# A change to a kernel

A Trainium2 kernel in raw Bass. Each change is traced through the code before it is run; then its result is given, and at the end why.

## The inputs

From the reference program:

~~~python
kernel_name = 'mk_gnn_preln_d4_gnn_r8_15e052'
~~~

The reference program's inputs, by name, type and shape:

~~~text
x: float32 [6250, 128]
src: int32 [100000]
dst: int32 [100000]
L0_gnn_W_neigh: float32 [128, 128]
L0_gnn_b_neigh: float32 [128]
L0_gnn_W_edge: float32 [128, 256]
L0_gnn_b_edge: float32 [128]
L0_gnn_W_lin: float32 [128, 256]
L0_gnn_b_lin: float32 [128]
L1_gnn_Wq: float32 [2, 128, 128]
L1_gnn_bq: float32 [2, 128]
L1_gnn_Wk: float32 [2, 128, 128]
L1_gnn_bk: float32 [2, 128]
L1_gnn_Wv: float32 [2, 128, 128]
L1_gnn_bv: float32 [2, 128]
L1_gnn_Wo: float32 [2, 128, 128]
L1_gnn_bo: float32 [2, 128]
L1_gnn_Wpos: float32 [2, 128, 128]
L1_gnn_bpos: float32 [2, 128]
L1_gnn_Wdeg: float32 [2, 1, 128]
L1_gnn_bdeg: float32 [2, 128]
L1_gnn_ln1_g: float32 [2, 128]
L1_gnn_ln1_b: float32 [2, 128]
L1_gnn_ln2_g: float32 [2, 128]
L1_gnn_ln2_b: float32 [2, 128]
L1_gnn_W1: float32 [2, 128, 512]
L1_gnn_b1: float32 [2, 512]
L1_gnn_W2: float32 [2, 512, 128]
L1_gnn_b2: float32 [2, 128]
L2_gnn_weight: float32 [128, 128]
L2_gnn_bias: float32 [128]
L3_gnn_W1: float32 [128, 128]
L3_gnn_b1: float32 [128]
L3_gnn_W2: float32 [128, 64]
L3_gnn_b2: float32 [64]
L3_gnn_Wd: float32 [64, 128]
L3_gnn_bd: float32 [128]
~~~

## The kernel

This version passes the check below. Parts that the changes do not touch are left out, as marked.

~~~python
import concourse.bass as bass
# ... lines 2 to 7 stand in the diff
AX = mybir.AxisListType
P = 128
N, E, D = 6250, 100000, 128
HEADS, HD, FF, DZ = 8, 16, 512, 64
NT = -(-N // P)
LAST = N - (NT - 1) * P
TG = 7
NG = NT // TG
assert NG * TG == NT
# ... lines 17 to 36 stand in the diff
class Events(dict):
    pass
def wait(eng, s, what, value, slot=None):
    if isinstance(value, int) and value <= 0:
        return
    eng.wait_ge(s[what] if slot is None else s[what][slot], value + s.base[what])
def gated(eng, passed):
    eng.sem_inc(passed)
class Chain:
    def __init__(self, eng, sem, per, base=0):
        self.eng, self.sem, self.per, self.base = eng, sem, per, base
    def turn(self, g):
        self.start, self.k = g * self.per + self.base, 0
    def link(self, ins):
        self.k += 1
        ins.then_inc(self.sem, 1)
        self.eng.wait_ge(self.sem, self.start + self.k)
    def end(self):
        assert self.k == self.per, (self.base, self.k, self.per)
def build(nc, a, out, debug=None):
    with ExitStack() as ctx:
        def sb(name, shape, dt=F32):
            return ctx.enter_context(nc.sbuf_tensor(name, shape, dt))
        def sem(name):
            return ctx.enter_context(nc.semaphore(name))
# ... lines 62 to 68 stand in the diff
        ACC = sb("ACC", [P, NT * AW])
# ... lines 70 to 84 stand in the diff
        WF2 = sb("WF2", [P, FF // P, D])
        B1T = sb("B1T", [P, FF // P])
        BL1 = sb("BL1", [P, 10, D])
        BIAS = sb("BIAS", [P, 5, D])
        COLUMNS = sb("COLUMNS", [P, 6])
        NODE = sb("NODE", [P, 8, NT])
        OUTD, IND, DEGN, RO, RI, DI, TMPN, MASK = (NODE[:, i, :] for i in range(8))
        ST = sb("ST", [P, TG, 6])
        MV = sb("MV", [P, TG, 2])
        RSTD = sb("RSTD", [P, TG])
        SD = sb("SD", [P, TG])
        EPS = sb("EPS", [P, 1])
        CT = sb("CT", [P, 2, TG])
# ... lines 98 to 105 left out
        M = SCR[:, 5120:5120 + 2 * S4 * L1W].rearrange("p (r s w) -> p r s w", r=2, s=S4)
# ... lines 107 to 110 left out
        XN = tmp(0).rearrange("p (t d) -> p t d", t=TG)
        XP = tmp(1).rearrange("p (t d) -> p t d", t=TG)
# ... lines 113 to 116 left out
        XB = ACC[:, NT * L1W:NT * L1W + TG * D].rearrange("p (t d) -> p t d", t=TG)
        XG = ACC[:, NT * L1W + TG * D:NT * L1W + 2 * TG * D].rearrange("p (t d) -> p t d", t=TG)
# ... lines 119 to 143 stand in the diff
        def end_phase(eng, key):
            n = phase[key] = phase.get(key, 0) + 1
# ... lines 146 to 159 left out
        column = {n: COLUMNS[:, i:i + 1] for i, n in enumerate(L1COLUMNS + ["b31", "b32"])}
# ... lines 161 to 167 left out
            return s.unsqueeze(3).broadcast_to([P, s.shape[1], HEADS, HD])
        def heads(ap):
# ... lines 170 to 182 stand in the diff
        once = ("oh", "tr", "oht", "exp", "prod", "att", "ex", "msg", "agg")
        names = dict(oh="onehot_built", tr="onehot_transposed", oht="onehot_t_copied",
                     exp="rows_expanded", prod="products_ready", red="products_reduced", att="scores_ready",
                     ex="exp_ready", msg="messages_ready", agg="edges_summed", acc="sums_added")
        sems = {k: sem(v) for k, v in names.items()}
        sems["staged"] = [sem(f"indices_staged{u}") for u in range(4)]
        sems["gath"] = [sem(f"gathered{u}") for u in range(4)]
# ... lines 190 to 197 left out
        ps, base = {}, dict.fromkeys(list(sems), 0)
# ... lines 199 to 208 left out
        meaning = dict(mv="variance_ready", sd="deviation_ready", h="h_ready", t="transposed", tc="transposed_copied", mm="product_ready", hp="table_rows",
# ... lines 210 to 213 left out
                       at="aggregate_transposed", atc="aggregate_t_copied", o="projected", hid="hidden_ready",
# ... lines 215 to 231 left out
        deg_step, deg_sum, deg_tot = sem("deg_step"), sem("deg_sum"), sem("deg_tot")
        out_done = sem("out_done")
        dD_pre = [sem(f"bias_step{l}") for l in range(2)]
        root_in, root_out = sem("root_operand_ready"), sem("root_ready")
        ind_step = sem("indegree_step")
# ... lines 237 to 248 left out
        def step_tiles(eng, o, gi):
            _, tiles = nc.values_load_multi_w_load_instructions(
                TILE[o][0:1, bass.ds(gi * S4, S4)], engines=(eng.engine,), min_val=0, max_val=NT - 1,
                skip_runtime_bounds_check_because="a count of the NT buckets that start by the step, less one")
            return tiles
        TABLE = {"diff": (tab_h, D), "att0": (tab_kv, 2 * D), "att1": (tab_kv, 2 * D), "conv": (tab_h, D),
                 "gcn1": (tab_h, D), "gcn2": (tab_z, DZ)}
        @block.sync
# ... lines 257 to 272 stand in the diff
                with sp.Fori(0, NG) as g:
                    wait(sp, s, ready, g + 1)
                    sp.dma_start(view[:, bass.ds(g * TG, TG), :], src).then_inc(s["st"], 16)
                    wait(sp, s, "st", (g + 1) * 16)
                    sp.sem_inc(s["free"])
            def load_l1(l):
                for n in L1MATS:
                    sp.dma_start(l1mat[n], a[n][l]).then_inc(w_l1, 16)
                for n in L1ROWS:
                    v = a[n][l, 0] if n == "Wdeg" else a[n][l]
                    sp.dma_start(row[n], v.partition_broadcast(P)).then_inc(w_l1, 16)
                for n in L1COLUMNS:
                    sp.dma_start(column[n], a[n][l].rearrange("(k one) -> k one", one=1)).then_inc(w_l1, 16)
                sp.dma_start(WF1[:, :], a["W1"][l]).then_inc(w_l1, 16)
                sp.dma_start(WF2[:, :, :], a["W2"][l].rearrange("(c k) d -> k c d", k=P)).then_inc(w_l1, 16)
                sp.dma_start(B1T[:, :], a["b1t"][l]).then_inc(w_l1, 16)
# ... lines 289 to 300 stand in the diff
                    for u in range(4):
                        load(it, u, False)
# ... lines 303 to 323 stand in the diff
                end_phase(sp, "sp")
                if l == 0:
# ... lines 326 to 336 left out
            sp.dma_start(out[(NT - 1) * P:N, :], X[0:LAST, NT - 1, :]).then_inc(out_done, 16)
            sp.wait_ge(out_done, 32)
        @block.gpsimd
        def _(pool):
            n = [0]
            def step(ins):
                n[0] += 1
                ins.then_inc(const_step, 1)
                pool.wait_ge(const_step, n[0])
            nc.gpsimd.memset(IDENT[:, :], 0.0)
# ... lines 347 to 353 stand in the diff
                                allow_small_or_imprecise_dtypes=True))
            step(nc.gpsimd.iota(IOTAS, [[1, STEPS]], base=0, channel_multiplier=0,
                                allow_small_or_imprecise_dtypes=True))
            step(nc.gpsimd.affine_select(out=IDENT[:, :], in_=IDENT[:, :], compare_op=ALU.not_equal, fill=1.0,
                                         base=0, pattern=[[-1, P]], channel_multiplier=1))
            step(nc.gpsimd.affine_select(out=BEFORE, in_=BEFORE, compare_op=ALU.is_gt, fill=0.0,
                                         base=0, pattern=[[1, P]], channel_multiplier=-1))
            nc.gpsimd.affine_select(out=MASK, in_=MASK, compare_op=ALU.is_gt, fill=0.0,
                                    base=N, pattern=[[-P, NT]], channel_multiplier=-1).then_inc(const_ready, 1)
            pool.wait_ge(list_cleared, 32)
# ... lines 364 to 414 stand in the diff
                    gated(pool, passed)
                    for q in range(PB // S4):
                        if not (first and u == 0):
                            wait(pool, s, freed, b * (PB // S4) + (q - 3))
                            gated(pool, passed)
# ... lines 420 to 445 stand in the diff
                end_phase(pool, "pool")
            gathers("conv", 1)
# ... lines 448 to 450 left out
            gathers("gcn2", 1)
            end_phase(pool, "pool")
# ... lines 453 to 470 stand in the diff
                if sig is not None:
                    ins.then_inc(sig, 1)
            def products(dst, pairs, sig):
                for j in range(TG):
                    for k, (t, w) in enumerate(pairs):
                        ins = nc.tensor.matmul(dst[:, j, :], t(j), w, start=k == 0, stop=k == len(pairs) - 1)
                if sig is not None:
# ... lines 478 to 491 stand in the diff
                w = {"att": L1W, "diff": D}.get(kind, TABLE[name][1])
                G = Gn
                def transpose(it, u):
                    gi = it * 4 + u
                    wait(pe, s, "oh", gi + 1)
                    wait(pe, s, "oht", gi - 1)
                    for j in range(S4):
                        ins = nc.tensor.transpose(R[0][:, (u % 2) * 512 + j * P:(u % 2) * 512 + (j + 1) * P],
                                                  OH[:, u % 4, j, :], IDENT[:, :])
                    ins.then_inc(s["tr"], 1)
                def expand(it, u):
                    gi = it * 4 + u
                    tiles = step_tiles(pe, o, gi)
                    wait(pe, s, "oht", gi + 1)
                    wait(pe, s, "att", gi - 1)
                    for j in range(S4):
                        ins = nc.tensor.matmul(R[1][:, (u % 2) * 512 + j * P:(u % 2) * 512 + (j + 1) * P],
                                               OHT[:, u % 2, j, :], Qf[:, bass.ds(tiles[j] * D, D)],
                                               start=True, stop=True)
                    ins.then_inc(s["exp"], 1)
                def summed(it, u):
# ... lines 513 to 519 left out
                    for j in range(S4):
                        oh = OH[:, u % 4, j, :]
                        at = j * 512 if kind == "diff" else u % 2 * 1024 + j * 256
                        dst = SUMS[:, at:at + w]
                        if kind == "att":
                            ins = nc.tensor.matmul(dst, oh, M[:, u % 2, j, :], start=True, stop=True)
                        else:
                            ins = nc.tensor.matmul(dst, oh, G[:, u, j, 0:w], start=True, stop=True)
                        if kind == "diff":
                            ins = nc.tensor.matmul(SUMS[:, at + D:at + AW], oh, M[:, u % 2, j, 0:D + 1],
# ... lines 530 to 698 left out
        def _(act):
# ... lines 700 to 705 left out
            def copied(dst, src, s, ready, done, g, k=P, how=ACT.Copy, **operands):
                wait(act, s, ready, g + 1)
                nc.scalar.activation(dst[0:k, :], src[0:k, 0:TG * D], how, **operands).then_inc(s[done], 1)
            def deviation(s, n):
                wait(act, s, "mv", n + 1)
                nc.scalar.activation(SD[:, :], MV[:, :, 1], ACT.Sqrt, bias=EPS[:, 0:1]).then_inc(s["sd"], 1)
# ... lines 712 to 717 stand in the diff
                copied(T1, R[0], dA, "t", "tc", g)
            end_phase(act, "act")
            def edge_pass(name):
                s, kind = ps[name], kind_of(name)
                def copy(it, u):
# ... lines 723 to 725 left out
                    nc.scalar.activation(OHT[:, u % 2, :, :].rearrange("p s w -> p (s w)"),
                                         R[0][:, (u % 2) * 512:(u % 2) * 512 + 512], ACT.Copy).then_inc(s["oht"], 1)
# ... lines 728 to 760 left out
            for l in range(2):
# ... lines 762 to 787 left out
                def gelu(g, *cs):
                    half = TG * P // 2
# ... lines 790 to 834 left out
        def _(dve):
            V = nc.vector
            def copied(dst, src):
# ... lines 838 to 927 stand in the diff
                    ins = V.bn_stats(ST[:, j, :], src(j))
                c.link(ins)
                gated(dve, passed)
                for j in range(TG):
                    ins = V.bn_aggr(MV[:, j, :], ST[:, j, :])
                ins.then_inc(s["mv"], 1)
                wait(dve, s, "sd", n + 1)
                c.link(V.reciprocal(RSTD[:, :], SD[:, :]))
                for j in range(TG):
                    ins = V.tensor_scalar(dst[:, j, :], src(j), MV[:, j, 0:1], RSTD[:, j:j + 1],
# ... lines 938 to 942 left out
            def turn_of(t, g):
                return t[:, bass.ds(g * TG, TG), :]
            def tile_in(t, g):
                return lambda j: t[:, bass.ds(g * TG + j, 1), :].rearrange("p t d -> p (t d)")
# ... lines 947 to 953 stand in the diff
                c.turn(g)
                layer_norm(c, dA, g, tile_in(X, g), XN)
                signal(V.tensor_scalar(XN[:, :, :], XN[:, :, :], 0.0, None, ALU.max), dA, "h", g)
                c.link(copied(turn_of(Y, g), XN[:, :, :]))
                wait(dve, dA, "mm", g + 1)
                wait(dve, dA, "free", g + 1)
# ... lines 960 to 971 stand in the diff
            def edge_pass(name, o):
                s, kind = ps[name], kind_of(name)
                w = {"att": L1W, "diff": AW}.get(kind, TABLE[name][1])
                G = Gw if kind == "att" else Gn
# ... lines 976 to 980 left out
                def add(it, u, tiles, j):
# ... lines 982 to 984 left out
                    wait(dve, s, "acc", gi * S4 + j)
                    at = j * 512 if kind == "diff" else u % 2 * 1024 + j * 256
                    dst = ACC[:, bass.ds(tiles[j] * w, w)]
                    V.tensor_tensor(dst, dst, SUMS[:, at:at + w], ALU.add).then_inc(s["acc"], 1)
                def body(it, u):
# ... lines 990 to 992 left out
                    tiles = None
                    if not (isinstance(gi, int) and gi == 0):
                        tiles = step_tiles(dve, o, before[0] * 4 + before[1])
                    def sums(*js):
# ... lines 997 to 1037 left out
                tiles = step_tiles(dve, o, GROUPS - 1)
# ... lines 1039 to 1079 left out
            for l in range(2):
# ... lines 1081 to 1096 left out
                def placed(g):
# ... lines 1098 to 1101 left out
                    for j in range(TG):
                        ins = V.scalar_tensor_tensor(XP[:, j, :], row["Wdeg"], CT[:, 0, j:j + 1], XP[:, j, :],
# ... lines 1104 to 1131 left out
                    projected(g)
                placed(NG - 1)
# ... lines 1134 to 1141 stand in the diff
                    c.turn(0)
                    c.link(V.tensor_copy(IND, accv[L1W][:, :, D + HEADS]))
# ... lines 1144 to 1290 left out
~~~

## The check

Each version is built for the chip and then run in the instruction-level simulator with its race detector on. The run must end, and the outputs must be finite and agree with the reference within bounds. A version can fail by a data race, a semaphore race, a deadlock, NaN or inf, wrong values, a read of memory that it has not written, or a refusal by the build. The simulator fills memory that was never written with NaN and refuses most reads of bytes that still belong to an earlier tile.

## Change 1, to the kernel above

~~~diff
--- before.py
+++ after.py
@@ -2,6 +2,8 @@
 from concourse import mybir
 from contextlib import ExitStack
 F32 = mybir.dt.float32
+F16 = mybir.dt.float16
+U16 = mybir.dt.uint16
 I32 = mybir.dt.int32
 ALU = mybir.AluOpType
 ACT = mybir.ActivationFunctionType
@@ -17,20 +19,21 @@
 SB = 28
 EC = -(-E // (P * 2 * SB)) * 2 * SB
 EFULL, EREST = E // EC, E % EC
-RB = 7
-assert NT % RB == 0
-PARTS = (0, 2, 7, EC // (2 * SB))
-EARLY = 14
 S4 = 4
 PB = 16
 STEPS = -(-((E - NT) // P + NT) // (2 * PB)) * 2 * PB
 GROUPS = STEPS // S4
 GTURNS = STEPS // PB // 4
-TURNS = [EC // (2 * SB), (EC - EARLY * (GTURNS - 1)) // (2 * SB)]
-assert TURNS[1] * 2 * SB + EARLY * (GTURNS - 1) == EC
+COLS = [EC, STEPS]
+SENT = [280, 280]
+RING = 8
+HALF = RING // 2
+assert all(n % (2 * SB) == 0 and (c - n) % RING == 0 for c, n in zip(COLS, SENT))
+VALID = 1 << 20
+LOW = 10
 AW = 2 * D + 1
 L1W = D + HEADS + 1
-OUT_OF_RANGE = 1 << 20
+UNPLACED = float(1 << 27)
 ENGINES = 5
 CHAIN = {"a": 5, "b": 10, "d0": 3, "e0": 4, "d1": 3, "e1": 4, "f": 4, "g": 0, "h": 0}
 TAIL = {"d0": 7, "e0": 2, "d1": 7, "e1": 6, "f": 1, "g": 1, "h": 1}
@@ -62,7 +65,7 @@
         tab_h = nc.dram_tensor("tab_h", (NT * P, D), F32, kind="Internal").ap()
         tab_kv = nc.dram_tensor("tab_kv", (NT * P, 2 * D), F32, kind="Internal").ap()
         tab_z = nc.dram_tensor("tab_z", (NT * P, DZ), F32, kind="Internal").ap()
-        lists = [nc.dram_tensor(f"list{o}", (P * STEPS, 2), I32, kind="Internal").ap() for o in range(2)]
+        lists = [nc.dram_tensor(f"list{o}", (P * STEPS, 1), I32, kind="Internal").ap() for o in range(2)]
         X = sb("X", [P, NT, D])
         Y = sb("Y", [P, NT, D])
         Q = sb("Q", [P, NT, D])
@@ -70,15 +73,15 @@
         accv = {w: ACC[:, 0:NT * w].rearrange("p (t w) -> p t w", w=w) for w in (AW, L1W, D, DZ)}
         LO = [sb(f"LO{o}", [P, STEPS]) for o in range(2)]
         TILE = [sb(f"TILE{o}", [1, STEPS], I32) for o in range(2)]
-        RECS = sb("RECS", [P, 3, EC], I32)
+        IDX = [sb(f"IDX{o}", [P, STEPS], I32) for o in range(2)]
         SCR = sb("SCR", [P, 7296])
         IOTA = sb("IOTA", [P, P])
         IDENT = sb("IDENT", [P, P])
         ONES = sb("ONES", [P, P])
         ZERO = sb("ZERO", [P, D])
-        STAGE = sb("STAGE", [P, 4, PB, 2], I32)
+        STAGE = sb("STAGE", [P, 4, PB], I32)
         SLOTS = sb("SLOTS", [P, 2, SB], I32)
-        PAIRS = sb("PAIRS", [P, 2, SB, 2], I32)
+        CODES = sb("CODES", [P, 2, SB], I32)
         WMAT = sb("WMAT", [P, 11, D])
         WL1 = sb("WL1", [P, 5, D])
         WF1 = sb("WF1", [P, FF])
@@ -119,25 +122,36 @@
         HS = tmp(5).rearrange("p (t d) -> p t d", t=TG)
         HS64 = tmp(5)[:, 0:TG * DZ].rearrange("p (t d) -> p t d", t=TG)
         Z64 = tmp(6)[:, 0:TG * DZ].rearrange("p (t d) -> p t d", t=TG)
-        LIST = SCR[:, 5376:5376 + 2 * STEPS].bitcast(I32).rearrange("p (s two) -> p s two", two=2)
-        col = [ACC[:, i * EC:(i + 1) * EC] for i in range(16)]
-        SRCI, DSTI = col[0].bitcast(I32), col[1].bitcast(I32)
-        HII, HI, RANK = col[2].bitcast(I32), col[3], col[6]
-        EQS, CUMS = (col[4], col[13]), (col[5], col[14])
-        SLOT, VAL, LOC = ([col[i].bitcast(I32), RECS[:, k, :]] for k, i in enumerate((7, 8, 9)))
-        POSA, POSB = col[13].bitcast(I32), col[14].bitcast(I32)
         Qf = Q[:, :, :].rearrange("p t d -> p (t d)")
-        GE, ONESC = ACC[:, 13 * EC:13 * EC + STEPS], col[15]
+        Yf = Y[:, :, :].rearrange("p t d -> p (t d)")
+        full = [ACC[:, i * STEPS:(i + 1) * STEPS] for i in range(15)]
+        SRCI, DSTI = full[0].bitcast(I32), full[1].bitcast(I32)
+        RANK, SPR, PPR, PAYA, PAYB, START128, VALS = full[2], full[3], full[4], full[5], full[6], full[7], full[8]
+        RANKI, LOWI, HIGHI, CODE, SLOT, LISTC = (full[i].bitcast(I32) for i in range(9, 15))
+        assert 15 * STEPS <= NT * AW
+        HW = STEPS // 2 + 32
+        half = [Yf[:, i * HW:(i + 1) * HW].bitcast(F16) for i in range(9)]
+        EQ, CUM, ONESC, TID, IOTAS16 = half[0:4], half[4:6], half[6], half[7], half[8]
+        OHS = Qf[:, 0:RING * STEPS // 2].bitcast(F16).rearrange("p (r s) -> p r s", r=RING)
+        OHP = Qf[:, RING * STEPS // 2:RING * STEPS // 2 + RING * P].bitcast(F16)\
+            .rearrange("p (r k s) -> p r k s", r=RING, k=2)
+        GE = SCR[:, 5376:5376 + STEPS]
+        half_consts = SCR[:, 5376 + STEPS:5376 + STEPS + 4 * P].bitcast(F16).rearrange("p (k s) -> p k s", s=P)
+        BEFORE16, ONES16, IDENT16, IOTA16 = (half_consts[:, i, :] for i in range(4))
+        DIAG = [half_consts[:, 4 + i, :] for i in range(4)]
         small = tmp(3, 2)
         IOTAS = small[:, 0:STEPS]
         BEFORE = small[:, STEPS:STEPS + P]
         STARTP = small[:, STEPS + P:STEPS + 2 * P]
-        CNT, NST, INCL, STARTS, BASE, NSTI, STARTT = (
-            small[:, STEPS + 2 * P + i * 64:STEPS + 2 * P + i * 64 + NT] for i in range(7))
+        NST, INCL, STARTS, NSTI, STARTT = (
+            small[:, STEPS + 2 * P + i * 64:STEPS + 2 * P + i * 64 + NT] for i in range(5))
         NSTI, STARTT = NSTI.bitcast(I32), STARTT[:, 0:1]
         R = [ctx.enter_context(nc.psum_tensor(f"R{i}", [P, 1024], F32)) for i in range(2)]
         SUMS = ctx.enter_context(nc.psum_tensor("SUMS", [P, 2048], F32))
         R += [SUMS[:, 0:1024], SUMS[:, 1024:2048]]
+        TOT, STARTR = SUMS[:, 1024:1024 + NT], SUMS[:, 1536:1536 + P]
+        def halves(ap, n):
+            return ap.rearrange("p (k n) -> p k n", k=2)[:, :, 0:n // 2]
         Rt = [r[:, 0:TG * D].rearrange("p (t d) -> p t d", t=TG) for r in R]
         phase_done, dense_done, passed = sem("phase_done"), sem("dense_done"), sem("passed")
         phase = {}
@@ -170,13 +184,14 @@
             return ap.rearrange("p t (h d) -> p t h d", h=HEADS)
         edges_in, x_in, w_in, w_l1, x_pad = sem("edges_in"), sem("x_in"), sem("w_in"), sem("w_l1"), sem("x_pad")
         const_ready, const_step = sem("const_ready"), sem("const_step")
-        early_staged, early_sent = sem("early_staged"), sem("early_scattered")
-        taken = sem("node_numbers_taken")
-        ids_cleared, list_cleared, clear_ready = sem("ids_cleared"), sem("list_cleared"), sem("clear_ready")
-        sort = [dict(step=sem(f"rank_step{o}"), counted=sem(f"bucket_counted{o}"), misc=sem(f"sort_step{o}"),
-                     counts=sem(f"counts_ready{o}"), sums=sem(f"bucket_sums{o}"), startp=sem(f"starts_ready{o}"),
+        list_cleared, clear_ready = sem("list_cleared"), sem("clear_ready")
+        ids_cleared, halves_ready = sem("ids_cleared"), sem("half_constants_ready")
+        sort = [dict(equal=sem(f"bucket_marked{o}"), scanned=sem(f"bucket_scanned{o}"), ranked=sem(f"bucket_ranked{o}"),
+                     picked=sem(f"ranks_picked{o}"), misc=sem(f"sort_step{o}"), startp=sem(f"starts_ready{o}"),
                      startt=sem(f"starts_transposed{o}"), ge=sem(f"reached_ready{o}"), tiles=sem(f"tiles_summed{o}"),
-                     slots=sem(f"slots_ready{o}"), staged=sem(f"scatter_staged{o}"),
+                     marked=sem(f"bucket_marked_again{o}"), diag=sem(f"start_diagonal{o}"), started=sem(f"starts_spread{o}"),
+                     slots=sem(f"slots_ready{o}"), staged=sem(f"scatter_staged{o}"), built=sem(f"one_hots_built{o}"),
+                     permuted=sem(f"columns_permuted{o}"),
                      sent=[sem(f"scattered{o}_{u}") for u in range(2)], listed=sem(f"list_loaded{o}"))
                 for o in range(2)]
         PASSES = ["diff", "att0", "att1", "conv", "gcn1", "gcn2"]
@@ -257,16 +272,20 @@
         def _(sp):
             sp.wait_ge(ids_cleared, 1)
             for ids, dst in ((a["src"], SRCI), (a["dst"], DSTI)):
-                sp.dma_start(dst[0:EFULL, :], ids[0:EFULL * EC].rearrange("(p c) -> p c", c=EC)).then_inc(edges_in, 16)
+                for first, last in ((0, 112), (112, EFULL)):
+                    sp.dma_start(dst[first:last, 0:EC], ids[first * EC:last * EC].rearrange("(p c) -> p c", c=EC))\
+                        .then_inc(edges_in, 16)
                 sp.dma_start(dst[EFULL:EFULL + 1, 0:EREST],
                              ids[EFULL * EC:E].rearrange("(p c) -> p c", c=EREST)).then_inc(edges_in, 16)
             sp.wait_ge(clear_ready, 1)
             for o in range(2):
-                sp.dma_start(lists[o].rearrange("(p s) two -> p s two", s=STEPS), LIST).then_inc(list_cleared, 16)
+                sp.dma_start(lists[o].rearrange("(p s) one -> p (s one)", s=STEPS), LISTC).then_inc(list_cleared, 16)
             sp.wait_ge(x_pad, 1)
             sp.dma_start(X[:, 0:NT - 1, :], a["x"][0:(NT - 1) * P, :].rearrange("(t p) d -> p t d", p=P))\
                 .then_inc(x_in, 16)
-            sp.dma_start(X[0:LAST, NT - 1, :], a["x"][(NT - 1) * P:N, :]).then_inc(x_in, 16)
+            for first, last in ((0, LAST // 16 * 16), (LAST // 16 * 16, LAST)):
+                sp.dma_start(X[first:last, NT - 1, :], a["x"][(NT - 1) * P + first:(NT - 1) * P + last, :])\
+                    .then_inc(x_in, 16)
             def store(table, src, s, ready):
                 view = table.rearrange("(t p) d -> p t d", p=P)
                 sp.sem_inc(s["free"])
@@ -289,12 +308,11 @@
             def stage_indices(name, o):
                 s = ps[name]
                 freed = "msg" if kind_of(name) == "att" else "agg"
-                entries = lists[o].rearrange("(p s) two -> p s two", s=STEPS)
                 def load(it, u, first):
                     b = it * 4 + u
                     if not first:
                         wait(sp, s, freed, b * (PB // S4) - 3 * (PB // S4))
-                    sp.dma_start(STAGE[:, u, :, :], entries[:, bass.ds(b * PB, PB), :]).then_inc(s["staged"][u], 16)
+                    sp.dma_start(STAGE[:, u, :], IDX[o][:, bass.ds(b * PB, PB)]).then_inc(s["staged"][u], 16)
                 for u in range(4):
                     load(0, u, True)
                 with sp.Fori(1, GTURNS) as it:
@@ -303,21 +321,21 @@
                 end_phase(sp, "sp")
             def load_list(o):
                 for u in range(2):
-                    sp.wait_ge(sort[o]["sent"][u], 16 * SB * TURNS[o])
-                if o == 1:
-                    sp.wait_ge(early_sent, 16 * EARLY * (GTURNS - 1))
-                sp.dma_start(LIST, lists[o].rearrange("(p s) two -> p s two", s=STEPS)).then_inc(sort[o]["listed"], 16)
+                    sp.wait_ge(sort[o]["sent"][u], 16 * SENT[o] // 2)
+                sp.dma_start(LISTC, lists[o].rearrange("(p s) one -> p (s one)", s=STEPS))\
+                    .then_inc(sort[o]["listed"], 16)
             load_l1(0)
+            sp.wait_ge(list_cleared, 32)
+            load_list(0)
+            sp.wait_ge(sort[1]["slots"], 1)
+            load_list(1)
             store(tab_h, HS[:, :, :], dA, "hp")
-            load_list(0)
             end_phase(sp, "sp")
             stage_indices("diff", 0)
             end_dense(sp)
             for l in range(2):
                 store(tab_kv, KV[:, :, :], dD[l], "kv")
                 end_phase(sp, "sp")
-                if l == 0:
-                    load_list(1)
                 stage_indices(f"att{l}", 1)
                 if l == 1:
                     store(tab_h, XP[:, :, :], dE[l], "hs")
@@ -347,7 +365,6 @@
             nc.gpsimd.memset(ONES[:, :], 1.0)
             nc.gpsimd.memset(ZERO[:, :], 0.0)
             nc.gpsimd.memset(EPS[:, :], 1e-5)
-            nc.gpsimd.memset(ONESC, 1.0)
             nc.gpsimd.memset(MASK, 1.0)
             step(nc.gpsimd.memset(BEFORE, 1.0))
             step(nc.gpsimd.iota(IOTA[:, :], [[1, P]], base=0, channel_multiplier=0,
@@ -364,51 +381,34 @@
             def scatters(o):
                 s = sort[o]
                 pool.wait_ge(s["slots"], 1)
-                def scatter(b, it, u, first):
+                def scatter(it, u, first):
+                    b = it * 2 + u
                     if not first:
                         pool.wait_ge(s["sent"][u], it * (16 * SB))
                         gated(pool, passed)
                     elif o == 1:
-                        if u == 0:
-                            pool.wait_ge(early_sent, 16 * EARLY * (GTURNS - 1))
-                        pool.wait_ge(sort[0]["sent"][u], 16 * SB * TURNS[0])
-                    nc.gpsimd.tensor_copy(PAIRS[:, u, :, 0], VAL[o][:, bass.ds(b * SB, SB)])
-                    nc.gpsimd.tensor_copy(PAIRS[:, u, :, 1], LOC[o][:, bass.ds(b * SB, SB)])
-                    nc.gpsimd.tensor_copy(SLOTS[:, u, :], SLOT[o][:, bass.ds(b * SB, SB)]).then_inc(s["staged"], 1)
+                        pool.wait_ge(sort[0]["sent"][u], 16 * SENT[0] // 2)
+                    nc.gpsimd.tensor_copy(CODES[:, u, :], CODE[:, bass.ds(b * SB, SB)])
+                    nc.gpsimd.tensor_copy(SLOTS[:, u, :], SLOT[:, bass.ds(b * SB, SB)]).then_inc(s["staged"], 1)
                     pool.wait_ge(s["staged"], b + 1)
                     gated(pool, passed)
                     for j in range(SB):
                         nc.gpsimd.indirect_dma_start(
-                            lists[o], bass.IndirectOffsetOnAxis(SLOTS[:, u, j:j + 1], 0), PAIRS[:, u, j, :], None,
+                            lists[o], bass.IndirectOffsetOnAxis(SLOTS[:, u, j:j + 1], 0), CODES[:, u, j:j + 1], None,
                             bounds_check=P * STEPS - 1, oob_is_err=False).then_inc(s["sent"][u], 16)
                 for u in range(2):
-                    scatter(u, 0, u, True)
-                for part, (first, last) in enumerate(zip(PARTS[:-1], PARTS[1:])):
-                    first, last = max(first, 1), min(last, TURNS[o])
-                    pool.wait_ge(s["slots"], part + 1)
-                    with pool.Fori(first, last) as it:
-                        for u in range(2):
-                            scatter(it * 2 + u, it, u, False)
+                    scatter(0, u, True)
+                with pool.Fori(1, SENT[o] // (2 * SB)) as it:
+                    for u in range(2):
+                        scatter(it, u, False)
             scatters(0)
+            scatters(1)
             end_phase(pool, "pool")
             def gathers(name, o):
                 s, kind = ps[name], kind_of(name)
                 table, w = TABLE[name]
                 freed = "msg" if kind == "att" else "agg"
                 G = Gw if kind == "att" else Gn
-                def stage_early(it):
-                    first = it * EARLY - EARLY + TURNS[1] * 2 * SB
-                    for k in range(2):
-                        nc.gpsimd.tensor_copy(PAIRS[:, 0, 0:EARLY, k], RECS[:, k + 1, bass.ds(first, EARLY)])
-                    nc.gpsimd.tensor_copy(SLOTS[:, 0, 0:EARLY], RECS[:, 0, bass.ds(first, EARLY)])\
-                        .then_inc(early_staged, 1)
-                    pool.wait_ge(early_staged, it)
-                    gated(pool, passed)
-                def scatter_early(u):
-                    for j in range(EARLY * u // 3, EARLY * (u + 1) // 3):
-                        nc.gpsimd.indirect_dma_start(
-                            lists[1], bass.IndirectOffsetOnAxis(SLOTS[:, 0, j:j + 1], 0), PAIRS[:, 0, j, :], None,
-                            bounds_check=P * STEPS - 1, oob_is_err=False).then_inc(early_sent, 16)
                 def block_of(it, u, first):
                     b = it * 4 + u
                     wait(pool, s, "staged", (it + 1) * 16, u)
@@ -420,26 +420,15 @@
                         for j in range(S4):
                             nc.gpsimd.indirect_dma_start(
                                 G[:, q, j, 0:w], None, table,
-                                bass.IndirectOffsetOnAxis(STAGE[:, u, q * S4 + j, 0:1], 0))\
+                                bass.IndirectOffsetOnAxis(STAGE[:, u, q * S4 + j:q * S4 + j + 1], 0))\
                                 .then_inc(s["gath"][q], 16)
                 for u in range(4):
                     block_of(0, u, True)
-                if kind == "diff":
-                    pool.wait_ge(sort[0]["sent"][0], 16 * SB * TURNS[0])
-                    gated(pool, passed)
                 with pool.Fori(1, GTURNS) as it:
-                    if kind == "diff":
-                        stage_early(it)
                     for u in range(4):
                         block_of(it, u, False)
-                        if kind == "diff" and u < 3:
-                            scatter_early(u)
-                    if kind == "diff":
-                        pool.wait_ge(early_sent, it * (16 * EARLY))
-                        gated(pool, passed)
                 end_phase(pool, "pool")
             gathers("diff", 0)
-            scatters(1)
             for l in range(2):
                 end_phase(pool, "pool")
                 gathers(f"att{l}", 1)
@@ -453,18 +442,60 @@
         @block.tensor
         def _(pe):
             pe.wait_ge(const_ready, 1)
-            def bucket_sums(o):
-                s = sort[o]
-                pe.wait_ge(s["counts"], 1)
-                nc.tensor.matmul(R[0][:, 0:NT], BEFORE, CNT, start=True, stop=True)
-                nc.tensor.matmul(R[0][:, 512:512 + NT], ONES[:, :], CNT, start=True, stop=True).then_inc(s["sums"], 1)
+            def rank(o):
+                s, c = sort[o], COLS[o]
+                h = c // 2
+                for t in range(NT):
+                    w, eq, cum = R[t % 2], EQ[t % 4], CUM[t % 2]
+                    pe.wait_ge(s["equal"], t + 1)
+                    if t >= 2:
+                        pe.wait_ge(s["picked"], t - 1)
+                    for k in range(2):
+                        nc.tensor.matmul(w[:, k * 512:k * 512 + h], BEFORE16, eq[:, k * h:(k + 1) * h],
+                                         start=True, stop=False)
+                    pe.wait_ge(s["scanned"], t + 1)
+                    for k in range(2):
+                        nc.tensor.matmul(w[:, k * 512:k * 512 + h], ONES16, cum[:, k * h:(k + 1) * h],
+                                         start=False, stop=True)
+                    nc.tensor.matmul(TOT[:, t:t + 1], ONES16, cum[:, c:c + 1], start=True, stop=True)\
+                        .then_inc(s["ranked"], 1)
                 pe.wait_ge(s["startp"], 1)
-                nc.tensor.transpose(R[1][:, 0:P], STARTP, IDENT[:, :]).then_inc(s["startt"], 1)
+                nc.tensor.transpose(STARTR, STARTP, IDENT[:, :]).then_inc(s["startt"], 1)
                 pe.wait_ge(s["ge"], 1)
-                h = STEPS // 2
-                nc.tensor.matmul(R[2][:, 0:h], ONES[:, :], GE[:, 0:h], start=True, stop=True)
-                nc.tensor.matmul(R[2][:, 512:512 + h], ONES[:, :], GE[:, h:STEPS], start=True, stop=True)\
-                    .then_inc(s["tiles"], 1)
+                pe.wait_ge(s["picked"], NT)
+                n = STEPS // 2
+                for k in range(2):
+                    ins = nc.tensor.matmul(R[0][:, k * 512:k * 512 + n], ONES[:, :], GE[:, k * n:(k + 1) * n],
+                                           start=True, stop=True)
+                ins.then_inc(s["tiles"], 1)
+                for t in range(NT):
+                    pe.wait_ge(s["marked"], t + 1)
+                    pe.wait_ge(s["diag"], t + 1)
+                    for k in range(2):
+                        ins = nc.tensor.matmul(SUMS[:, k * 512:k * 512 + h], DIAG[t % 4], EQ[t % 4][:, k * h:(k + 1) * h],
+                                               start=t == 0, stop=t == NT - 1)
+                    ins.then_inc(s["started"], 1)
+            def permute(o):
+                s, n = sort[o], (COLS[o] - SENT[o]) // RING
+                w = STEPS // 2
+                def column(it, u, first, last):
+                    if u % HALF == 0:
+                        pe.wait_ge(s["built"], it * 2 + (u // HALF + 1))
+                    for k in range(2):
+                        for q in range(2):
+                            at = k * 1024 + q * 512
+                            ins = nc.tensor.matmul(SUMS[:, at:at + w], OHP[:, u, k, :], OHS[:, u, q * w:(q + 1) * w],
+                                                   start=first and u == 0, stop=last and u == RING - 1)
+                    if u % HALF == HALF - 1:
+                        ins.then_inc(s["permuted"], 1)
+                pe.wait_ge(s["slots"], 1)
+                for u in range(RING):
+                    column(0, u, True, False)
+                with pe.Fori(1, n - 1) as it:
+                    for u in range(RING):
+                        column(it, u, False, False)
+                for u in range(RING):
+                    column(n - 1, u, False, True)
             def transposes(dst, src, sig, w=D):
                 for j in range(TG):
                     ins = nc.tensor.transpose(dst[0:w, j * P:(j + 1) * P], src(j), IDENT[:, :])
@@ -478,14 +509,16 @@
                     ins.then_inc(sig, 1)
             def tile_of(t, k=P):
                 return lambda j: t[0:k, j * P:(j + 1) * P]
-            bucket_sums(0)
+            pe.wait_ge(halves_ready, 1)
+            for o in range(2):
+                rank(o)
+                permute(o)
             pe.wait_ge(w_in, 16 * LOADS)
             with pe.Fori(0, NG) as g:
                 wait(pe, dA, "h", g + 1)
                 transposes(R[0], lambda j: XN[:, j, :], dA["t"])
                 wait(pe, dA, "tc", g + 1)
                 products(Rt[1], [(tile_of(T1), mat["Wn"])], dA["mm"])
-            bucket_sums(1)
             end_phase(pe, "pe")
             def edge_pass(name, o):
                 s, kind = ps[name], kind_of(name)
@@ -712,6 +745,15 @@
             for n in ("b31", "b32"):
                 v = a[n]
                 act.dma_start(column[n][0:v.shape[0]], v.rearrange("(k one) -> k one", one=1)).then_inc(w_in, 16)
+            def diagonals(o):
+                s = sort[o]
+                act.wait_ge(s["startp"], 1)
+                for t in range(NT):
+                    if t >= 4:
+                        act.wait_ge(s["started"], t - 3)
+                    nc.scalar.activation(DIAG[t % 4], IDENT16, ACT.Copy, scale=STARTS[:, t:t + 1]).then_inc(s["diag"], 1)
+            for o in range(2):
+                diagonals(o)
             act.wait_ge(w_in, 16 * LOADS)
             with act.Fori(0, NG) as g:
                 deviation(dA, g)
@@ -838,90 +880,135 @@
                 return V.tensor_scalar(dst, src, 0.0, None, ALU.add)
             V.memset(SRCI, NT * P)
             V.memset(DSTI, NT * P).then_inc(ids_cleared, 1)
-            V.memset(LIST[:, :, 0], 0)
-            V.memset(LIST[:, :, 1], -1).then_inc(clear_ready, 1)
+            V.memset(LISTC, 0).then_inc(clear_ready, 1)
             V.memset(X[:, NT - 1, :], 0.0).then_inc(x_pad, 1)
+            V.memset(ONESC, 1.0)
+            V.memset(ONES16, 1.0)
+            for cum in CUM:
+                V.memset(cum[:, 0:1], 0.0)
             dve.wait_ge(const_ready, 1)
-            dve.wait_ge(edges_in, 64)
-            def bucket(o, key, val):
-                s = sort[o]
-                m = Chain(dve, s["misc"], 100)
+            V.tensor_copy(BEFORE16, BEFORE)
+            V.tensor_copy(IDENT16, IDENT[:, :])
+            V.tensor_copy(IOTA16, IOTA[:, :])
+            V.tensor_copy(IOTAS16[:, 0:STEPS], IOTAS).then_inc(halves_ready, 1)
+            dve.wait_ge(halves_ready, 1)
+            dve.wait_ge(edges_in, 96)
+            chain = [Chain(dve, sort[o]["misc"], 100) for o in range(2)]
+            for m in chain:
                 m.turn(0)
-                V.tensor_copy(VAL[o], val)
-                V.tensor_single_scalar(LOC[o], key, P - 1, ALU.bitwise_and)
-                m.link(V.tensor_single_scalar(HII, key, P.bit_length() - 1, ALU.logical_shift_right))
-                V.tensor_copy(HI, HII)
-                m.link(V.memset(RANK, 0.0))
-                with dve.Fori(0, NT // RB) as it:
-                    for k in range(RB):
-                        if k >= 2:
-                            dve.wait_ge(s["counted"], it * RB + (k - 1))
-                        h = bass.ds(it * RB + k, 1)
-                        V.tensor_scalar(EQS[k % 2], HI, IOTA[:, h], 0.0, ALU.is_equal, ALU.add,
-                                        accum_out=CNT[:, h]).then_inc(s["counted"], 1)
-                    dve.wait_ge(s["counted"], it * RB + RB)
-                V.memset(STARTP, 1e9).then_inc(s["counts"], 1)
-                dve.wait_ge(s["sums"], 1)
-                m.link(V.tensor_scalar(NSTI, R[0][:, 512:512 + NT], float(P - 1), None, ALU.add))
+            def rank(o):
+                s, c, m = sort[o], COLS[o], chain[o]
+                h = c // 2
+                def equal(t, what):
+                    V.tensor_scalar(EQ[t % 4][:, 0:c], TID[:, 0:c], float(t), None, ALU.is_equal).then_inc(s[what], 1)
+                def pick(t):
+                    dve.wait_ge(s["ranked"], t + 1)
+                    if t:
+                        dve.wait_ge(s["picked"], t)
+                    V.copy_predicated(RANK[:, 0:c].rearrange("p (k n) -> p k n", k=2),
+                                      EQ[t % 4][:, 0:c].bitcast(U16).rearrange("p (k n) -> p k n", k=2),
+                                      halves(R[t % 2], c)).then_inc(s["picked"], 1)
+                m.link(V.memset(RANK, UNPLACED))
+                equal(0, "equal")
+                for t in range(NT):
+                    if t + 1 < NT:
+                        if t >= 3:
+                            dve.wait_ge(s["picked"], t - 2)
+                        equal(t + 1, "equal")
+                    dve.wait_ge(s["equal"], t + 1)
+                    V.tensor_tensor_scan(CUM[t % 2][:, 1:c + 1], ONESC[:, 0:c], EQ[t % 4][:, 0:c], 0.0, ALU.mult, ALU.add)\
+                        .then_inc(s["scanned"], 1)
+                    if t >= 1:
+                        pick(t - 1)
+                V.memset(STARTP, 1e9)
+                dve.wait_ge(s["ranked"], NT)
+                m.link(V.tensor_scalar(NSTI, TOT, float(P - 1), None, ALU.add))
+                pick(NT - 1)
                 m.link(V.tensor_single_scalar(NSTI, NSTI, P.bit_length() - 1, ALU.logical_shift_right))
                 m.link(V.tensor_copy(NST, NSTI))
                 m.link(V.tensor_tensor_scan(INCL, ONESC[:, 0:NT], NST, 0.0, ALU.mult, ALU.add))
                 m.link(V.tensor_tensor(STARTS, INCL, NST, ALU.subtract))
                 V.tensor_copy(STARTP[:, 0:NT], STARTS).then_inc(s["startp"], 1)
-                m.link(V.scalar_tensor_tensor(BASE, STARTS, float(P), R[0][:, 0:NT], ALU.mult, ALU.add))
+                dve.wait_ge(s["picked"], NT)
+                for t in range(2):
+                    equal(t, "marked")
+                m.link(V.tensor_copy(RANKI[:, 0:c], RANK[:, 0:c]))
                 dve.wait_ge(s["startt"], 1)
-                m.link(V.tensor_copy(STARTT, R[1][:, 0:1]))
+                m.link(V.tensor_copy(STARTT, STARTR[:, 0:1]))
                 V.tensor_scalar(GE, IOTAS, STARTT, None, ALU.is_ge).then_inc(s["ge"], 1)
+                V.tensor_single_scalar(LOWI[:, 0:c], RANKI[:, 0:c], P - 1, ALU.bitwise_and)
+                m.link(V.tensor_single_scalar(HIGHI[:, 0:c], RANKI[:, 0:c], P.bit_length() - 1, ALU.logical_shift_right))
+                m.link(V.tensor_copy(PPR[:, 0:c], LOWI[:, 0:c]))
+                for t in range(2, NT):
+                    if t >= 4:
+                        dve.wait_ge(s["started"], t - 3)
+                    equal(t, "marked")
                 dve.wait_ge(s["tiles"], 1)
-                half = STEPS // 2
-                for k in range(2):
-                    m.link(V.tensor_scalar(TILE[o][0:1, k * half:(k + 1) * half], R[2][0:1, k * 512:k * 512 + half],
-                                           -1.0, None, ALU.add))
-                done = 0
-                for part in range(len(PARTS) - 1):
-                    cols = slice(PARTS[part] * 2 * SB, PARTS[part + 1] * 2 * SB)
-                    carries = part < len(PARTS) - 2
-                    steps = []
-                    for k in range(RB + 1):
-                        if k < RB:
-                            steps += ([("equal", k)] if k == 0 else []) + [("count", k)]
-                        if k >= 1:
-                            steps += [("add", k - 1)]
-                        if k + 1 < RB:
-                            steps += [("equal", k + 1)]
-                        if k < RB:
-                            steps += ([("carry", k)] if carries else []) + [("pick", k)]
-                    needs = dict(equal=None, count="equal", carry="count", pick="carry" if carries else "count", add="pick")
-                    if part:
-                        dve.wait_ge(s["step"], done)
-                    with dve.Fori(0, NT // RB) as it:
-                        start = it * len(steps) + done
-                        for what, k in steps:
-                            h, eq, cum = bass.ds(it * RB + k, 1), EQS[k % 2][:, cols], CUMS[k % 2][:, cols]
-                            if needs[what]:
-                                dve.wait_ge(s["step"], start + steps.index((needs[what], k)) + 1)
-                            if what == "equal":
-                                ins = V.tensor_scalar(eq, HI[:, cols], IOTA[:, h], None, ALU.is_equal)
-                            elif what == "count":
-                                ins = V.tensor_tensor_scan(cum, ONESC[:, cols], eq, BASE[:, h], ALU.mult, ALU.add)
-                            elif what == "carry":
-                                ins = copied(BASE[:, h], CUMS[k % 2][:, cols.stop - 1:cols.stop])
-                            elif what == "pick":
-                                ins = V.tensor_tensor(cum, eq, cum, ALU.mult)
-                            else:
-                                ins = V.tensor_tensor(RANK[:, cols], RANK[:, cols], cum, ALU.add)
-                            ins.then_inc(s["step"], 1)
-                    done += len(steps) * (NT // RB)
-                    dve.wait_ge(s["step"], done)
-                    eq, cum, low, high = (v[:, cols] for v in (EQS[0], CUMS[0], POSA, POSB))
-                    m.link(V.tensor_scalar(HII[:, cols], RANK[:, cols], -1.0, None, ALU.add))
-                    V.tensor_single_scalar(low, HII[:, cols], P - 1, ALU.bitwise_and)
-                    m.link(V.tensor_single_scalar(high, HII[:, cols], P.bit_length() - 1, ALU.arith_shift_right))
-                    m.link(V.tensor_scalar(eq, HI[:, cols], float(NT), float(OUT_OF_RANGE), ALU.is_equal, ALU.mult))
-                    m.link(V.scalar_tensor_tensor(cum, low, float(STEPS), high, ALU.mult, ALU.add))
-                    V.tensor_tensor(SLOT[o][:, cols], cum, eq, ALU.add).then_inc(s["slots"], 1)
-                    dve.wait_ge(s["slots"], part + 1)
-            bucket(0, SRCI, DSTI)
+                n = STEPS // 2
+                m.link(V.tensor_scalar(TILE[o][0:1, :].rearrange("p (k n) -> p k n", k=2), halves(R[0][0:1, :], STEPS),
+                                       -1.0, None, ALU.add))
+                if o == 0:
+                    m.link(V.tensor_scalar(START128.rearrange("p (k n) -> p k n", k=2), halves(R[0], STEPS),
+                                           -1.0, float(P), ALU.add, ALU.mult))
+                dve.wait_ge(s["started"], NT)
+                m.link(V.tensor_tensor(SPR[:, 0:c].rearrange("p (k n) -> p k n", k=2),
+                                       HIGHI[:, 0:c].rearrange("p (k n) -> p k n", k=2), halves(SUMS[:, 0:1024], c), ALU.add))
+                V.scalar_tensor_tensor(SLOT[:, 0:SENT[o]], PPR[:, 0:SENT[o]], float(STEPS), SPR[:, 0:SENT[o]],
+                                       ALU.mult, ALU.add).then_inc(s["slots"], 1)
+                dve.wait_ge(s["slots"], 1)
+            def payload(o, key, value):
+                m, c = chain[o], COLS[o]
+                m.link(V.tensor_single_scalar(LOWI[:, 0:c], key, P - 1, ALU.bitwise_and))
+                m.link(V.scalar_tensor_tensor(CODE[:, 0:c], LOWI[:, 0:c], float(1 << 13), value, ALU.mult, ALU.add))
+                m.link(V.tensor_scalar(CODE[:, 0:c], CODE[:, 0:c], float(VALID), None, ALU.add))
+                V.tensor_single_scalar(LOWI[:, 0:c], CODE[:, 0:c], (1 << LOW) - 1, ALU.bitwise_and)
+                m.link(V.tensor_single_scalar(HIGHI[:, 0:c], CODE[:, 0:c], LOW, ALU.logical_shift_right))
+                V.tensor_copy(PAYA[:, 0:c], LOWI[:, 0:c])
+                m.link(V.tensor_copy(PAYB[:, 0:c], HIGHI[:, 0:c]))
+            def build_columns(o):
+                s, n = sort[o], (COLS[o] - SENT[o]) // RING
+                def column(it, u, first):
+                    at = bass.ds(it * RING + (SENT[o] + u), 1)
+                    if not first and u % HALF == 0:
+                        dve.wait_ge(s["permuted"], it * 2 + (u // HALF - 1))
+                    V.tensor_scalar(OHS[:, u, :], IOTAS16[:, 0:STEPS], SPR[:, at], None, ALU.is_equal)
+                    for k, pay in enumerate((PAYA, PAYB)):
+                        ins = V.tensor_scalar(OHP[:, u, k, :], IOTA16, PPR[:, at], pay[:, at], ALU.is_equal, ALU.mult)
+                    if u % HALF == HALF - 1:
+                        ins.then_inc(s["built"], 1)
+                for u in range(RING):
+                    column(0, u, True)
+                with dve.Fori(1, n) as it:
+                    for u in range(RING):
+                        column(it, u, False)
+            def merge(o):
+                s, m = sort[o], chain[o]
+                dve.wait_ge(s["permuted"], 2 * ((COLS[o] - SENT[o]) // RING))
+                codes = RANKI.rearrange("p (k n) -> p k n", k=2)
+                copied(RANK.rearrange("p (k n) -> p k n", k=2), halves(SUMS[:, 0:1024], STEPS))
+                dve.wait_ge(s["listed"], 16)
+                m.link(V.tensor_tensor(RANK, RANK, LISTC, ALU.add))
+                m.link(V.scalar_tensor_tensor(codes, halves(SUMS[:, 1024:2048], STEPS), float(1 << LOW),
+                                              RANK.rearrange("p (k n) -> p k n", k=2), ALU.mult, ALU.add))
+                V.tensor_single_scalar(IDX[o][:, :], RANKI, (1 << 13) - 1, ALU.bitwise_and)
+                m.link(V.tensor_single_scalar(HIGHI, RANKI, 13, ALU.logical_shift_right))
+                m.link(V.tensor_scalar(LO[o][:, :], HIGHI, float(-P), None, ALU.add))
+            payload(0, SRCI[:, 0:EC], DSTI[:, 0:EC])
+            m = chain[0]
+            m.link(V.tensor_single_scalar(HIGHI[:, 0:EC], SRCI[:, 0:EC], P.bit_length() - 1, ALU.logical_shift_right))
+            m.link(V.tensor_copy(TID[:, 0:EC], HIGHI[:, 0:EC]))
+            rank(0)
+            build_columns(0)
+            merge(0)
+            m = chain[1]
+            m.link(V.tensor_tensor(VALS, START128, LO[0][:, :], ALU.add))
+            payload(1, IDX[0][:, :], VALS)
+            V.tensor_single_scalar(LOWI, RANKI, 20, ALU.logical_shift_right)
+            m.link(V.tensor_single_scalar(HIGHI, IDX[0][:, :], P.bit_length() - 1, ALU.logical_shift_right))
+            m.link(V.scalar_tensor_tensor(VALS, LOWI, -64.0, HIGHI, ALU.mult, ALU.add))
+            m.link(V.tensor_scalar(TID[:, 0:STEPS], VALS, 64.0, None, ALU.add))
+            rank(1)
+            build_columns(1)
             def layer_norm(c, s, n, src, dst, what=None, g=None):
                 gated(dve, passed)
                 for j in range(TG):
@@ -947,7 +1034,7 @@
             def signal(ins, s, what, g):
                 ins.then_inc(s[what], 1)
                 wait(dve, s, what, g + 1)
-            dve.wait_ge(x_in, 32)
+            dve.wait_ge(x_in, 48)
             dve.wait_ge(w_in, 16 * LOADS)
             c = Chain(dve, dA["steps"], CHAIN["a"], dA.base["steps"])
             with dve.Fori(0, NG) as g:
@@ -960,12 +1047,7 @@
                 signal(V.tensor_tensor(HS[:, :, :], Rt[1], over_tiles(bias["bn"]), ALU.add), dA, "hp", g)
                 c.link(copied(turn_of(Q, g), HS[:, :, :]))
                 c.end()
-            bucket(1, DSTI, SRCI)
-            def take_list(o):
-                dve.wait_ge(sort[o]["listed"], 16)
-                V.tensor_copy(LO[o][:, :], LIST[:, :, 1]).then_inc(taken, 1)
-                dve.wait_ge(taken, o + 1)
-            take_list(0)
+            merge(1)
             V.memset(ACC[:, :], 0.0)
             V.memset(OUTD, 0.0)
             end_phase(dve, "dve")
@@ -1134,8 +1216,6 @@
                 projected(NG - 2)
                 projected(NG - 1)
                 end_phase(dve, "dve")
-                if l == 0:
-                    take_list(1)
                 edge_pass(f"att{l}", 1)
                 if l == 0:
                     c = Chain(dve, ind_step, 5)
~~~

### Trace

1. The hunks in order.
 - Constants: F16/U16; RB, PARTS, EARLY and TURNS go; COLS=[EC,STEPS], SENT=[280,280], RING=8, VALID, LOW, UNPLACED=2^27.
 - DRAM: `lists` becomes one I32 wide.
 - SBUF: RECS goes; IDX, STAGE [P,4,PB] and CODES come. `full` lies in ACC, `half` in Y, OHS/OHP in Q, GE and the half constants in SCR.
 - PSUM: TOT and STARTR in SUMS.
 - Semaphores: the sort set is renewed; `halves_ready` is new.
 - SP: split edge and x loads, two list loads early.
 - Pool: both scatters come before phase "diff"; gathers read STAGE.
 - PE: `rank`, `permute`. ACT: `diagonals`. DVE: rank, payload, build_columns, merge.

2. Sizes. P*2*SB=7168; 100000/7168=13.95, so EC=14*56=784. EFULL=127, EREST=432. NT=49, and (100000-49)//128=780, +49=829; 829/32 rounds up to 26, so STEPS=832. GROUPS=208, GTURNS=13. 784-280=504=63*8 and 832-280=552=69*8; 280=5*56. The assertion holds.

3. Space. ACC is 49*257=12593 columns; 15*832=12480 fits. HW=448 words gives 896 halves; CUM needs 833, and 9*448=4032 of Y's 6272. OHS takes 8*416=3328 words of Q and OHP 8*128=1024, total 4352 of 6272. The SCR half constants start at 6208 and take 512 words, ending at 6720, under 7296. They give 512*2/128=8 slots, as BEFORE16 to DIAG[3] need. The new tensors are IDX 6656 bytes and CODES 224; RECS returned 9408. Growth is negative.

4. Does GE/half-constant space overlap `small` = tmp(3,2)? IOTAS+BEFORE+STARTP+5*64 = 832+256+320=1408 columns from tmp(3). XN, T1 and the others are at unprinted offsets, although tmp strides of `TG * D` = 896 would put tmp(3,2) at 2688 to 4480. LISTC is full[14] in ACC, so SCR 5376 no longer holds it. tmp(6) would begin at 5376 and is Z64, used later. No overlap with the sort shows.

5. Rank, first trips. DVE writes EQ[0], then EQ[1], waits equal>=1, scans to CUM[0][1:785]. PE at t=0 waits equal>=1 and multiplies BEFORE16 into R[0] banks 0 and 1 (h=392, under 512). It waits scanned>=1, adds ONES16 times cum[0:784], the exclusive prefix. CUM column 0 is memset to zero and never rewritten. TOT column t in bank 2 of SUMS uses cum[:,784], start=True; each is a single group, so clearing bits harms none. `pick(0)` runs after scanned for t=1. At t=2 the scan overwrites CUM[0]; PE's reads of t=0 ended at ranked>=1, which pick(0) waited for. EQ[t+1] reuses EQ[t-3]; its last readers, PE and pick(t-3), are covered by picked>=t-2. The close holds. R[t%2] reuse at t>=2 waits picked>=t-1, which is pick(t-2).

6. Does TOT share a bank with a DVE reader while PE writes? NSTI reads TOT after ranked>=49, PE's last matmul there. PE next writes STARTR, column 1536, bank 3, after startp. R[0] tiles wait picked>=49. Then the diagonal sums go to SUMS 0..., banks 0 and 1. DVE's STARTT reads bank 3. All are distinct banks.

7. ordering of the second marking: `equal(0,"marked")` and `equal(1)` overwrite EQ after picked>=49, and PE's reads ended at ranked 49. Indices 2 and 3 likewise. For t>=4, started>=t-3 covers the earlier PE read of EQ[t-4]. PE needs marked, diag. ACT at t>=4 waits started>=t-3. DVE's loop reaches marked 49 without needing `tiles`; PE's tiles come before started, and need ge, which comes earlier. No cycle. PE accumulates start at t=0 over two different banks. fp16 STARTS is at most 832, exact; fp16 cum is at most 832, exact.

8. STARTS is read by ACT while DVE continues; for o=1 DVE rewrites STARTS only after started>=49 of o=0, which follows all diag. DIAG for o=1: started(0) 49 was met by DVE before startp(1). Fine, and `STARTS` scale is an SBUF pointer.

9. Values. RANK holds the rank within the bucket, PPR=rank&127, SPR=(rank>>7)+start. Unplaced: TID for padding 6272>>7=49, never equal. RANK=2^27, int, low 0, high 2^20, SUMS for them 0. SPR=2^20; SLOT=2^20, above P*STEPS-1=106495, skipped. In the one-hot, IOTAS16 never equals 2^20. SPR compared in fp32 against fp16 input works.

10. Payload 0: (src&127)*8192+dst+2^20 stays below 2^21+8192, exact under 2^24. LOW part under 1024, HIGH up to 2048: 2^21/1024=2048; the maximum is (2^20+127*8192+6271)>>10 = 2046, under 2048, exact in fp16. Padding dst=6272 is never placed. `CODE` as I32 scalar_tensor_tensor is converted. merge: A + list + B*1024; the list contributes the whole code where scattered, A where permuted. Exact. IDX is the low 13 bits, LO=(code>>13)-128: empty gives -128, which matches no iota. Valid gives src&127, as key for list 0. Index 0 for empty gathers row 0 harmlessly.

11. List 1 derives from list 0's slots: full src = 128*tile + LO. START128=(tiles-1)*128, from the GE count including entries 49..127=1e9, which give 0. VALS=START128+LO. For empty slots LO=-128 and VALS can be -128, giving CODE over IDX 0: 0*8192-128+2^20, positive. TID: LOWI=RANKI>>20 is 1 valid, 0 empty; VALS=-64*v+high, +64: valid gives high, empty gives 64+. No match from 0 to 48. fp16 TID exact. LOWI is written by payload(1) and read by PAYA copy before the new RANKI shift: `V.tensor_copy(PAYA, LOWI)` then a link on the PAYB copy. DVE completes in order, so that link closes it.

12. IDX[0] as key and HIGHI sources: merge's IDX and RANK are linked. But does merge(0) write HIGHI while others read? PE reads none. LISTC: merge(0) reads it; SP's `load_list(1)` writes it after slots(1)>=1, later on DVE than the linked read. But the pool scatter of list 1 must finish first: it waits sent. sent[u] for 140 columns each: 5 trips*28=140, 16*140. Count matches 16*280//2. SP's store dA comes after load_list(1), and DVE's phase-a loop precedes merge(1).

13. CODE/SLOT reuse: payload(1) rewrites CODE while pool reads CODE for scatters(0)? DVE passed listed>=16, which follows sent all. Good. SLOT for o=1 likewise.

14. Does the node phase "a" overwrite live data? Between build_columns(1) and merge(1), DVE writes Y (`turn_of(Y,g)`) and Q (`turn_of(Q,g)`). PE `permute(1)` reads OHS/OHP in Q, up to the last matmul. PE runs permute(1) before the phase-a loop, so DVE's `wait(mm, g+1)` precedes Q writes, and matmuls complete in program order. Y holds EQ/CUM/TID/IOTAS16, read by PE before started, and by DVE itself in build_columns. Y is written after `h`, on DVE's own queue. XN is in tmp(0).

15. PSUM meanwhile: phase a uses R[0] and R[1]; SUMS keeps the permuted sums until merge(1). R[2]/R[3] use in phase a is not printed, and the printed lines use only Rt[1] and R[0]. For o=1 rank, PE writes TOT in bank 2, which merge(0) read; `equal` of rank(1) follows merge. PE's R[0]: START128 read linked. Good. HS is read from SP later; ACC is memset after merge(1).

16. build_columns trips: RING 8, HALF 4, n=63. Trip 1 u=0 waits permuted>=1 (first half of trip 0), u=4 waits >=2. PE trip 0 u=0 waits built>=1; u=4 >=2. Last PE trip 62 waits 125, 126. merge waits 126. The first column of build(1): OHS reuse follows merge(0). Only the last instruction of each half increments; DVE is strict FIFO. PE start flags clear each of four banks once, at u=0 of trip 0. But SUMS banks 0,1 at permute start: SPR's read came before slots, waited. 

17. The wait on "slots" at DVE covers SPR. SPR is fp32, PPR fp32, as scalar pointers; PAYA too. copy_predicated with a U16 mask and fp32 data: element sizes differ, mask nonzero 0x3C00. The mask is an integer view; legality is not stated otherwise. The data source is PSUM, single. TID for o=0 `TID[:, 0:EC]` fp16 values up to 49 are fine.

18. Ordering within `rank`: `m.link(V.memset(RANK, UNPLACED))` precedes picks. In rank(1) RANK is overwritten: merge(0)'s RANKI is a different slot, but rank(1) later writes RANKI after its readers. m.link NSTI comes before pick(48), harmless. Between equal(t) and pick, V reads EQ after equal wait. STARTP memset to 1e9 then the copy of STARTS over it, with links between. STARTP in rank(1): PE's transpose of o=0 ended at startt.

19. Initial semaphores: edges_in 3 loads*2=6*16=96 matches. The split 0..112 and 112..127 fit. x_in 3*16=48; LAST=6250-6144=106, splits 96 and 10. SCR `BEFORE16` is written by DVE from BEFORE after const_ready. MASK in NODE is separate. ones: ONESC in Y is written with no link before the scan, but halves_ready waits follow on the same FIFO engine. ACT reads IDENT16 after startp. list_cleared: DVE later writes full[14]? LISTC only, loaded after list_cleared>=32, by SP. Does SP's load_list(0) need `sent`, from pool, which needs list_cleared; no cycle.

20. Pool: STAGE for phase diff needs IDX[0] written: SP's end_phase waits DVE's end after merge(1). Pool's gathers wait staged. Freed waits unchanged. The pool's CODES copy on DVE-shared ports is no hazard. For scatters(1) with sent(0) waited, CODES reuse is safe; SLOTS likewise.

21. Weighing: every traced wait meets its count and every narrowed number stays exact. The riskiest new access is phase a's write of Q over OHS/OHP, closed by PE's program order before "mm". The residual doubt is the mixed-width `copy_predicated` and unprinted lines. A pass is forecast.

Verdict before the run: it passes the check (chance of passing: 77 in 100).

### Result

The version failed with a data race.

~~~text
RaceCondition: Single-core race (core 0)
READ(ACC) without proper synchronization with prior op WRITE(ACC) which is DVE instruction #1748, but this READ is only synchronized with DVE instructions through #1747.
Prior Instruction I-11270 : DVE TensorScalarPtr wait:S[columns_permuted0]>=126 out=[dt.float32@ACC_set+1664:[[12593, 128], [1, 832]]] in=[dt.float32@SUMS_set:[[2048, 128], [512, 2], [1, 416]], 0] op0=AluOpType.add reverse0=False op1=AluOpType.bypass reverse1=False apply_transpose=False is_tensor_scalar_addr=False is_scalar_tensor_tensor=False is_tensor_tensor_scan=False negate_second_output=False 
Current Instruction I-11272 : DVE TensorTensor wait:S[list_loaded0]>=16 out=[dt.float32@ACC_set+1664:[[12593, 128], [1, 832]]] in=[dt.float32@ACC_set+1664:[[12593, 128], [1, 832]], dt.int32@ACC_set+11648:[[12593, 128], [1, 832]]] op=AluOpType.add  update:S[sort_step0]++1
~~~

## Trying a fix

The message names two DVE instructions of `merge(0)`. The writer, which waits for `columns_permuted0` at 126, is `copied(RANK..., halves(SUMS[:, 0:1024], STEPS))`. The reader waits for `list_loaded0` at 16 and is the `tensor_tensor` adding LISTC to RANK. Offset 1664 is 2 * 832, or `full[2]`, RANK; 11648 is 14 * 832, LISTC. Change 1 wrote the copy without an increment. The `listed` wait covers the list's DMA but not this copy, and queue order does not make a same-engine read after a write safe. Step 12's statement that RANK is linked is false here. The repair must make DVE wait for the copy's completion; `m.link` does so, and `copied` returns the instruction. One line serves both calls of `merge`. The other printed DVE writes of the sort are linked or waited for before their readers.

~~~diff
--- before.py
+++ after.py
@@ -986,5 +986,5 @@
                 dve.wait_ge(s["permuted"], 2 * ((COLS[o] - SENT[o]) // RING))
                 codes = RANKI.rearrange("p (k n) -> p k n", k=2)
-                copied(RANK.rearrange("p (k n) -> p k n", k=2), halves(SUMS[:, 0:1024], STEPS))
+                m.link(copied(RANK.rearrange("p (k n) -> p k n", k=2), halves(SUMS[:, 0:1024], STEPS)))
                 dve.wait_ge(s["listed"], 16)
                 m.link(V.tensor_tensor(RANK, RANK, LISTC, ALU.add))
~~~

The link increments `sort_step` when the copy ends and waits for that count before LISTC is added, in both merges. Later links count on from `self.k`, no `end()` is called on these chains, and the wait depends on nothing but DVE's own copy, so no deadlock arises. No space is added. The remaining risk is a fault that the first race hid, in the second ranking, phase a over Y and Q, or the unprinted edge passes; none is found in the printed lines. Chance of passing: 82 in 100.

The patched version passed the check.

The run confirms the repair in the simulator with its race detector; the patched version was not run on a chip. The patch cures the fault: the wait it adds is the one the add needed, and the change stays whole. The add needs both the copy and the list, so waiting for the copy first gives up no needed overlap. `merge(1)` is mended by the same line, though no run tested it alone.

## Why change 1 failed

The deciding rule is in the Trainium skill's page "VectorE: DVE Perf Modes": the DRAIN does not make a same-engine read-after-write safe. A `tensor_copy` reading the tail of a tile just written saw stale columns on trn2, with no semaphore and no intervening Vector op; a sequencer wait is not such an op.

Before the change there was no `merge`: `take_list` signalled its copy into LO with `taken` and waited for it, and each step of the old RANK loop was waited for by its reader.

Whether a chip would return stale values here is not shown: the measured copy read only the tail, while this add starts at column 0, and a late list might hide the hazard.

The trace in hindsight. Step 12 went wrong: "merge's IDX and RANK are linked". The add into RANK is linked, but the copy that first fills RANK is not. Step 10 used the same lines for their arithmetic only, and no step paired that write with the read after it. Steps 15 and 16 looked at PSUM and the `permuted` wait around the same copy, not at its output.

The printed code showed the gap: `copied` only returns the instruction, and the phase-a loop wraps it as `c.link(copied(turn_of(Q, g), HS[:, :, :]))`, while `merge` discards it.

Steps 11 and 19 lean on a later increment in the same Vector queue. There a linked or signalled later instruction is waited for before the reader, as with `PAYA`. `merge` has no such later increment between the copy and the add. Step 16's "DVE is strict FIFO" orders the queue; it does not make a bare write visible to the next read. Step 21's claim that every traced wait meets its count is beside the point, since the wait was missing, and the access that it called the riskiest is not the one that failed.

To carry over. When a change adds a chain of Vector instructions, check for each one that its result is read only after a wait that shows it complete, or, by a later Vector instruction, after an explicit drain; such a wait can be on the increment of its own or of a later Vector compute instruction, on that of a later Vector drain, as in `end_phase`, or on a semaphore of another engine or a DMA that was itself ordered after such an increment. A wait on a DMA that was not ordered after the write, as with `listed` here, does not count.
